# Bias folding in the residual stack: affine terms moved into the message table and output bias, with a runtime choice between two softplus forms

A Trainium2 kernel in raw Bass, reviewed for correctness before it was run.

## The reference

~~~python
import numpy as np
import jax
import jax.numpy as jnp
def _softmax(x, axis=-1):
    return jax.nn.softmax(x, axis=axis)
def _gelu(x):
    return jax.nn.gelu(x, approximate=True)
def _silu(x):
    return jax.nn.silu(x)
def _sigmoid(x):
    return jax.nn.sigmoid(x)
def _layernorm(x, axis=-1, eps=1e-05):
    m = jnp.mean(x, axis=axis, keepdims=True)
    v = jnp.var(x, axis=axis, keepdims=True)
    return (x - m) / jnp.sqrt(v + eps)
def _scatter_add(tgt, idx, src, axis=0):
    return tgt.at[idx].add(src)
def _segment_sum(src, seg, n):
    return jax.ops.segment_sum(src, seg, n)
kernel_name = 'mk_gnn_resnorm_d1_gnn_r64_6111ef'
def setup_inputs(seed: int=0):
    np.random.seed(seed)
    _w = jnp.asarray
    def _rec_inputs():
        import jax
        import jax.numpy as jnp
        _gk = jax.random.key(seed)
        x = -0.000202 + 1 * jax.random.normal(jax.random.fold_in(_gk, 1), (100000, 128), jnp.float32)
        src = jax.random.randint(jax.random.fold_in(_gk, 2), (25000,), 0, 100000, jnp.int32)
        dst = jnp.minimum((100000 * jax.random.uniform(jax.random.fold_in(_gk, 3), (25000,)) ** 2.0).astype(jnp.int32), 99999)
        _o = jnp.argsort(dst, stable=True)
        src = src[_o]
        dst = dst[_o]
        edge_attr_64 = jax.random.uniform(jax.random.fold_in(_gk, 12), (25000, 64), jnp.float32, 0.0, 1)
        return (x, src, dst, edge_attr_64)
    x, src, dst, edge_attr_64 = _rec_inputs()
    def _L0_gnn_setup():
        import jax, jax.numpy as jnp
        import numpy as np
        LN2 = 0.6931471805599453
        def ssp(x):
            return jax.nn.softplus(x) - LN2
        N_ATOMS, N_EDGES, K_RBF, F_DIM, N_RES = (50000, 10000, 64, 128, 3)
        key = jax.random.key(seed)
        ks = jax.random.split(key, 16)
        sF = 1.0 / np.sqrt(F_DIM)
        sK = 1.0 / np.sqrt(K_RBF)
        return {'x': jax.random.normal(ks[0], (N_ATOMS, F_DIM), jnp.float32), 'rbf': jax.random.uniform(ks[1], (N_EDGES, K_RBF), jnp.float32), 'idx_i': jnp.sort(jax.random.randint(ks[2], (N_EDGES,), 0, N_ATOMS, jnp.int64)), 'idx_j': jax.random.randint(ks[3], (N_EDGES,), 0, N_ATOMS, jnp.int64), 'W_k2f': jax.random.normal(ks[4], (K_RBF, F_DIM), jnp.float32) * sK, 'W_i': jax.random.normal(ks[5], (F_DIM, F_DIM), jnp.float32) * sF, 'b_i': jnp.zeros((F_DIM,), jnp.float32), 'W_j': jax.random.normal(ks[6], (F_DIM, F_DIM), jnp.float32) * sF, 'b_j': jnp.zeros((F_DIM,), jnp.float32), 'W_res1': jax.random.normal(ks[7], (N_RES, F_DIM, F_DIM), jnp.float32) * sF, 'b_res1': jnp.zeros((N_RES, F_DIM), jnp.float32), 'W_res2': jax.random.normal(ks[8], (N_RES, F_DIM, F_DIM), jnp.float32) * sF, 'b_res2': jnp.zeros((N_RES, F_DIM), jnp.float32), 'W_out': jax.random.normal(ks[9], (F_DIM, F_DIM), jnp.float32) * sF, 'b_out': jnp.zeros((F_DIM,), jnp.float32), 'u': jnp.ones((F_DIM,), jnp.float32)}
    _L0_gnn_all = _L0_gnn_setup()
    _L0_gnn_in = {k: v for k, v in _L0_gnn_all.items() if k in ('W_k2f', 'W_i', 'b_i', 'W_j', 'b_j', 'W_res1', 'b_res1', 'W_res2', 'b_res2', 'W_out', 'b_out', 'u')}
    del _L0_gnn_all
    return {'x': x, 'src': src, 'dst': dst, 'edge_attr_64': edge_attr_64, 'L0_gnn_W_k2f': _L0_gnn_in['W_k2f'], 'L0_gnn_W_i': _L0_gnn_in['W_i'], 'L0_gnn_b_i': _L0_gnn_in['b_i'], 'L0_gnn_W_j': _L0_gnn_in['W_j'], 'L0_gnn_b_j': _L0_gnn_in['b_j'], 'L0_gnn_W_res1': _L0_gnn_in['W_res1'], 'L0_gnn_b_res1': _L0_gnn_in['b_res1'], 'L0_gnn_W_res2': _L0_gnn_in['W_res2'], 'L0_gnn_b_res2': _L0_gnn_in['b_res2'], 'L0_gnn_W_out': _L0_gnn_in['W_out'], 'L0_gnn_b_out': _L0_gnn_in['b_out'], 'L0_gnn_u': _L0_gnn_in['u']}
def reference(x, src, dst, edge_attr_64, L0_gnn_W_k2f, L0_gnn_W_i, L0_gnn_b_i, L0_gnn_W_j, L0_gnn_b_j, L0_gnn_W_res1, L0_gnn_b_res1, L0_gnn_W_res2, L0_gnn_b_res2, L0_gnn_W_out, L0_gnn_b_out, L0_gnn_u):
    import jax
    import jax.numpy as jnp
    def _L0_gnn_ref(x, rbf, idx_i, idx_j, W_k2f, W_i, b_i, W_j, b_j, W_res1, b_res1, W_res2, b_res2, W_out, b_out, u):
        import jax, jax.numpy as jnp
        import numpy as np
        LN2 = 0.6931471805599453
        def ssp(x):
            return jax.nn.softplus(x) - LN2
        N_ATOMS, N_EDGES, K_RBF, F_DIM, N_RES = (50000, 10000, 64, 128, 3)
        n_atoms = x.shape[0]
        xa = ssp(x)
        g = rbf @ W_k2f
        xi = ssp(xa @ W_i + b_i)
        xj_feat = ssp(xa @ W_j + b_j)
        pxj = g * xj_feat[idx_j]
        xj = jax.ops.segment_sum(pxj, idx_i, num_segments=n_atoms)
        m = xi + xj
        for l in range(W_res1.shape[0]):
            y = ssp(m)
            m = m + (ssp(y @ W_res1[l] + b_res1[l]) @ W_res2[l] + b_res2[l])
        m = ssp(m)
        return u * x + (m @ W_out + b_out)
    x = _layernorm(x + _L0_gnn_ref(x, edge_attr_64, src, dst, L0_gnn_W_k2f, L0_gnn_W_i, L0_gnn_b_i, L0_gnn_W_j, L0_gnn_b_j, L0_gnn_W_res1, L0_gnn_b_res1, L0_gnn_W_res2, L0_gnn_b_res2, L0_gnn_W_out, L0_gnn_b_out, L0_gnn_u), axis=-1)
    return x
_drawn_inputs = setup_inputs
def setup_inputs(seed=0):
    import zlib
    import numpy as np
    out = dict(_drawn_inputs(seed))
    spreads = {'L0_gnn_b_i': (0.0, 0.555),
     'L0_gnn_b_j': (0.0, 0.8),
     'L0_gnn_b_res1': (0.0, 0.337),
     'L0_gnn_b_res2': (0.0, 0.1),
     'L0_gnn_b_out': (0.0, 0.1),
     'L0_gnn_u': (1.0, 0.2)}
    factors = {'edge_attr_64': 4.982}
    for name, (base, spread) in spreads.items():
        noise = np.random.default_rng([zlib.crc32(name.encode()), seed]).standard_normal(out[name].shape)
        drawn = base * np.exp(spread * noise) if base else spread * noise
        out[name] = jnp.asarray(drawn.astype(out[name].dtype))
    for name, factor in factors.items():
        out[name] = (out[name] * factor).astype(out[name].dtype)
    return out
~~~

## The kernel before

This version passed the check below.

~~~python
import math
import concourse.bass as bass
from concourse import mybir
from contextlib import ExitStack
F = 128
LN2 = math.log(2.0)
CAP = 40.0
EPS = 1e-5
def gnn_kernel(nc, x, src, dst, edge_attr, w_k2f, w_i, b_i, w_j, b_j, w_res1, b_res1, w_res2, b_res2,
               w_out, b_out, u, out):
    fp32 = mybir.dt.float32
    i32 = mybir.dt.int32
    u32 = mybir.dt.uint32
    ALU = mybir.AluOpType
    ACT = mybir.ActivationFunctionType
    N = x.shape[0]
    E, K = edge_attr.shape
    NRES = w_res1.shape[0]
    GROUP = 1024
    TILES = GROUP // 128
    HALF = 512
    PAIR = 2 * GROUP
    PAIRS = -(-N // PAIR)
    LAST = N - PAIR
    STEPS = 3 + 2 * NRES
    PER = 2 * STEPS
    EG = 512
    ET = EG // 128
    EGROUPS = -(-E // EG)
    TAIL = E - (EGROUPS - 1) * EG
    TAILP = TAIL // ET
    assert TAIL % ET == 0 and EGROUPS % 2 == 1
    DUMP = N + 1
    ZROWS = 22
    ZCHUNKS = -(-(DUMP + EG) // (128 * ZROWS))
    ACC_ROWS = 128 * ZROWS * ZCHUNKS
    acc = nc.dram_tensor("message_sums", (ACC_ROWS, F), fp32, kind="Internal").ap()
    acc_z = acc.rearrange("(p r) f -> p (r f)", p=128)
    ctx = ExitStack()
    with ctx:
        def sb(name, shape, dt=fp32):
            return ctx.enter_context(nc.sbuf_tensor(name, shape, dt))
        def sem(name):
            return ctx.enter_context(nc.semaphore(name))
        ident = sb("ident", [128, 128])
        negln2 = sb("negln2", [128, 128])
        ones_row = sb("ones_row", [1, 128])
        w1 = sb("w1", [128, NRES, F])
        w2 = sb("w2", [128, NRES, F])
        wi = sb("wi", [128, F])
        wj = sb("wj", [128, F])
        wo = sb("wo", [128, F])
        wk = sb("wk", [K, F])
        braw = sb("braw", [128, 1 + 2 * NRES])
        bias = sb("bias", [128, 2 + 2 * NRES])
        bj_raw = sb("bj_raw", [1, F])
        bj = sb("bj", [1, F])
        bo_raw = sb("bo_raw", [128, F])
        bo = sb("bo", [128, F])
        u1 = sb("u1", [128, F])
        zeros = sb("zeros", [128, ZROWS * F])
        dst_i = sb("dst_i", [128, EGROUPS * ET], i32)
        src_i = sb("src_i", [128, EGROUPS * ET], i32)
        src_f = sb("src_f", [128, EGROUPS * ET])
        dump_i = sb("dump_i", [128, EGROUPS * ET], i32)
        dump_f = sb("dump_f", [128, ET])
        diff_f = sb("diff_f", [128, EGROUPS * ET])
        mask = sb("mask", [128, ET, ET, 128])
        dst_now = sb("dst_now", [128, 2, ET], i32)
        xe = sb("xe", [128, 2, ET, F])
        attr = sb("attr", [128, 2, ET, K])
        srow = sb("srow", [128, 2, EG], i32)
        srow_tail = sb("srow_tail", [128, EG], i32)
        ee = sb("ee", [128, 2, EG])
        te = sb("te", [128, 2, EG])
        xaT = sb("xaT", [128, 2, EG])
        attrT = sb("attrT", [K, 2, EG])
        xjf = sb("xjf", [128, EG])
        pxj = sb("pxj", [128, 2, EG])
        same = sb("same", [128, 2, ET, ET, 128])
        cnt = sb("cnt", [128, 2, ET])
        sel = sb("sel", [128, ET])
        rows = sb("rows", [128, 2, ET], u32)
        comb = sb("comb", [128, 2, EG])
        x_nat = sb("x_nat", [128, 2, TILES, F])
        xj_nat = sb("xj_nat", [128, 2, TILES, F])
        z = sb("z", [128, 2, TILES, F])
        e = sb("e", [128, 2, GROUP])
        t = sb("t", [128, 2, GROUP])
        ug = sb("ug", [128, 2, GROUP])
        stats = sb("stats", [128, 2, TILES, 6])
        mv = sb("mv", [128, 2, TILES, 2])
        veps = sb("veps", [128, 2, TILES])
        mhalf = sb("mhalf", [128, TILES])
        minus1 = sb("minus1", [128, TILES])
        epsv = sb("epsv", [128, TILES])
        rstd = sb("rstd", [128, 2, TILES])
        nmr = sb("nmr", [128, 2, TILES])
        ps = ctx.enter_context(nc.psum_tensor("ps", [128, 8, 512], fp32))
        s_w = sem("weights_loaded")
        s_idx = sem("indices_loaded")
        s_pad = sem("padding_set")
        s_const = sem("constants_made")
        s_cdve = sem("constants_dve")
        s_bps = sem("bias_sums_ready")
        s_bias = sem("biases_ready")
        s_zero = sem("zeros_ready")
        s_zf = sem("table_zeroed")
        s_ga = [sem("gathered_even"), sem("gathered_odd")]
        s_la = [sem("edge_loads_even"), sem("edge_loads_odd")]
        s_pass = sem("pool_passed")
        s_dpass = sem("vector_passed")
        s_now = sem("gather_indices_ready")
        s_xT = sem("edge_xT")
        s_aT = sem("edge_attrT")
        s_aTs = sem("edge_attrT_sbuf")
        s_ex = sem("edge_exp")
        s_ln = sem("edge_ln")
        s_xa = sem("edge_xa_ready")
        s_J = sem("edge_J_ready")
        s_G = sem("edge_G_ready")
        s_ex2 = sem("edge_exp2")
        s_ln2 = sem("edge_ln2")
        s_xjf = sem("edge_xjf")
        s_px = sem("edge_pxj_ready")
        s_same = sem("edge_same_ready")
        s_sel = sem("edge_sel")
        s_rows = sem("edge_rows_ready")
        s_D = sem("edge_D_ready")
        s_comb = sem("edge_comb_ready")
        s_sc = sem("scattered")
        s_x = [sem("x_loaded_A"), sem("x_loaded_B")]
        s_xj = [sem("xj_loaded_A"), sem("xj_loaded_B")]
        s_pe = sem("product_ready")
        s_exp = sem("exp_ready")
        s_log = sem("log_ready")
        s_min = sem("capped")
        s_u = sem("softplus_ready")
        s_o = sem("output_product_ready")
        s_z = sem("z_ready")
        s_st = sem("stats_ready")
        s_mv = sem("mean_var_ready")
        s_xm = sem("x_times_u")
        s_xu = sem("x_part_ready")
        s_ve = sem("var_eps")
        s_rs = sem("rstd_ready")
        s_nm = sem("shift_ready")
        s_norm = sem("normalised")
        s_out = [sem("stored_A"), sem("stored_B")]
        block = ctx.enter_context(nc.Block())
        NW = 12 * 16
        def bank(s, q):
            return 4 * q + (2 if s % 2 else 0)
        def edges(engine, step):
            step(0, 0, True, False, False)
            step(0, 1, True, True, False)
            with engine.Fori(1, EGROUPS // 2) as k:
                step(k, 0, True, True, True)
                step(k, 1, True, True, True)
            k = EGROUPS // 2
            step(k, 0, True, True, True)
            step(k, 1, False, True, True)
            step(k + 1, 0, False, False, True)
        @block.sync
        def _(sp):
            full = (EGROUPS - 1) * EG
            sp.wait_ge(s_pad, 1)
            for dram, tile in ((dst, dst_i), (src, src_i)):
                with nc.allow_non_contiguous_dma(reason="one row of four indices per partition and group"):
                    sp.dma_start(tile[:, 0:(EGROUPS - 1) * ET].rearrange("p (g j) -> p g j", j=ET),
                                 dram[0:full].rearrange("(g p j) -> p g j", p=128, j=ET)).then_inc(s_idx, 16)
                    sp.dma_start(tile[0:TAILP, (EGROUPS - 1) * ET:EGROUPS * ET],
                                 dram[full:E].rearrange("(p j) -> p j", j=ET)).then_inc(s_idx, 16)
            def load_edges(g, k, p, tail=False):
                if not tail:
                    sp.dma_start(attr[:, p, :, :],
                                 edge_attr[bass.ds(g * EG, EG), :].rearrange("(p j) c -> p j c", j=ET)
                                 ).then_inc(s_la[p], 16)
                    sp.dma_start(srow[:, p, :],
                                 src[bass.ds(g * EG, EG)].rearrange("(o e) -> o e", o=1)
                                 .to_broadcast((128, EG))).then_inc(s_la[p], 16)
                else:
                    sp.dma_start(attr[0:TAILP, p, :, :],
                                 edge_attr[full:E, :].rearrange("(p j) c -> p j c", j=ET)).then_inc(s_la[p], 16)
                    sp.dma_start(srow_tail[:, 0:TAIL],
                                 src[full:E].rearrange("(o e) -> o e", o=1)
                                 .to_broadcast((128, TAIL))).then_inc(s_la[p], 16)
            load_edges(0, 0, 0)
            load_edges(1, 0, 1)
            sp.dma_start(wi[:, :], w_i).then_inc(s_w, 16)
            sp.dma_start(wj[:, :], w_j).then_inc(s_w, 16)
            sp.dma_start(wo[:, :], w_out).then_inc(s_w, 16)
            sp.dma_start(wk[:, :], w_k2f).then_inc(s_w, 16)
            sp.dma_start(w1[:, :, :], w_res1.rearrange("l k f -> k l f")).then_inc(s_w, 16)
            sp.dma_start(w2[:, :, :], w_res2.rearrange("l k f -> k l f")).then_inc(s_w, 16)
            with nc.allow_non_contiguous_dma(reason="bias columns, once"):
                sp.dma_start(braw[:, 0:1], b_i.rearrange("(f o) -> f o", o=1)).then_inc(s_w, 16)
                sp.dma_start(braw[:, 1:1 + NRES], b_res1.rearrange("l f -> f l")).then_inc(s_w, 16)
                sp.dma_start(braw[:, 1 + NRES:1 + 2 * NRES], b_res2.rearrange("l f -> f l")).then_inc(s_w, 16)
            sp.dma_start(bj_raw[:, :], b_j.rearrange("(o f) -> o f", o=1)).then_inc(s_w, 16)
            sp.dma_start(bo_raw[:, :], b_out.rearrange("(o f) -> o f", o=1).to_broadcast((128, F))).then_inc(s_w, 16)
            sp.dma_start(u1[:, :], u.rearrange("(o f) -> o f", o=1).to_broadcast((128, F))).then_inc(s_w, 16)
            def load_x(base, q):
                sp.dma_start(x_nat[:, q, :, :], x[bass.ds(base + q * GROUP, GROUP), :]
                             .rearrange("(p j) f -> p j f", j=TILES)).then_inc(s_x[q], 16)
            def load_xj(base, q):
                sp.dma_start(xj_nat[:, q, :, :], acc[bass.ds(base + q * GROUP, GROUP), :]
                             .rearrange("(p j) f -> p j f", j=TILES)).then_inc(s_xj[q], 16)
            sp.wait_ge(s_zero, 1)
            with sp.Fori(0, ZCHUNKS) as c:
                sp.dma_start(acc_z[:, bass.ds(c * (ZROWS * F), ZROWS * F)], zeros[:, :]).then_inc(s_zf, 16)
            with sp.Fori(1, EGROUPS // 2) as k:
                for p in range(2):
                    sp.wait_ge(s_aT, 2 * k + p - 1)
                    sp.wait_ge(s_same, 2 * k + p - 1)
                    load_edges(2 * k + p, k, p)
            k = EGROUPS // 2
            sp.wait_ge(s_aT, 2 * k - 1)
            sp.wait_ge(s_same, 2 * k - 1)
            load_edges(None, k, 0, tail=True)
            load_x(0, 0)
            load_x(0, 1)
            sp.wait_ge(s_sc, EGROUPS * ET * 16)
            load_xj(0, 0)
            load_xj(0, 1)
            def store(i, base, q):
                sp.wait_ge(s_norm, 2 * i + q + 1)
                sp.dma_start(out[bass.ds(base + q * GROUP, GROUP), :].rearrange("(p j) f -> p j f", j=TILES),
                             z[:, q, :, :]).then_inc(s_out[q], 16)
            def pair(i, base_next, base_before):
                if base_before is not None:
                    store(i - 1, base_before, 0)
                    store(i - 1, base_before, 1)
                for q in range(2):
                    sp.wait_ge(s_xm, 2 * i + q + 1)
                    sp.wait_ge(s_pe, 2 * (PER * i + q) + 2)
                    load_x(base_next, q)
                for q in range(2):
                    sp.wait_ge(s_pe, 2 * (PER * i + 4 + q) + 2)
                    load_xj(base_next, q)
            pair(0, PAIR, None)
            with sp.Fori(1, PAIRS - 2) as i:
                pair(i, (i + 1) * PAIR, (i - 1) * PAIR)
            pair(PAIRS - 2, LAST, (PAIRS - 3) * PAIR)
            store(PAIRS - 2, (PAIRS - 2) * PAIR, 0)
            store(PAIRS - 2, (PAIRS - 2) * PAIR, 1)
            sp.wait_ge(s_out[0], 16 * (PAIRS - 1))
            sp.wait_ge(s_out[1], 16 * (PAIRS - 1))
            store(PAIRS - 1, LAST, 0)
            store(PAIRS - 1, LAST, 1)
            sp.wait_ge(s_out[0], 16 * PAIRS)
            sp.wait_ge(s_out[1], 16 * PAIRS)
        @block.gpsimd
        def _(pool):
            nc.gpsimd.memset(dst_i[:, (EGROUPS - 1) * ET:], 0)
            nc.gpsimd.memset(srow_tail[:, :], N)
            nc.gpsimd.memset(src_i[:, (EGROUPS - 1) * ET:], N).then_inc(s_pad, 1)
            nc.gpsimd.memset(zeros[:, :], 0.0).then_inc(s_zero, 1)
            nc.gpsimd.memset(ident[:, :], 0.0).then_inc(s_const, 1)
            nc.gpsimd.memset(negln2[:, :], -LN2)
            nc.gpsimd.memset(ones_row[:, :], 1.0)
            nc.gpsimd.memset(mhalf[:, :], -0.5)
            nc.gpsimd.memset(minus1[:, :], -1.0)
            nc.gpsimd.memset(epsv[:, :], EPS)
            nc.gpsimd.memset(mask[:, :, :, :], 1.0).then_inc(s_const, 1)
            nc.gpsimd.iota(dump_i[:, :].rearrange("p (g j) -> p g j", j=ET), pattern=[[0, EGROUPS], [128, ET]],
                           base=DUMP, channel_multiplier=1)
            pool.wait_ge(s_const, 1)
            nc.gpsimd.affine_select(out=ident[:, :], in_=ident[:, :], compare_op=ALU.not_equal, fill=1.0, base=0,
                                    pattern=[[-1, 128]], channel_multiplier=1)
            pool.wait_ge(s_const, 2)
            for j in range(ET):
                last = nc.gpsimd.affine_select(out=mask[:, j, :, :], in_=mask[:, j, :, :], compare_op=ALU.is_ge,
                                               fill=0.0, base=j, pattern=[[-1, ET], [-ET, 128]],
                                               channel_multiplier=ET)
            last.then_inc(s_const, 1)
            pool.wait_ge(s_idx, 64)
            def gather(g, p):
                nc.gpsimd.tensor_copy(dst_now[:, p, :], dst_i[:, bass.ds(g * ET, ET)]).then_inc(s_now, 1)
                pool.wait_ge(s_now, g + 1)
                pool.sem_inc(s_pass, 1)
                for j in range(ET):
                    nc.gpsimd.indirect_dma_start(
                        out=xe[:, p, j, :], out_offset=None, in_=x,
                        in_offset=bass.IndirectOffsetOnAxis(ap=dst_now[:, p, j:j + 1], axis=0)
                    ).then_inc(s_ga[p], 16)
            gather(0, 0)
            def step(k, p, front, mid, back):
                g = 2 * k + p
                if front and not (isinstance(k, int) and k == EGROUPS // 2):
                    if not (isinstance(g, int) and g == 0):
                        pool.wait_ge(s_xT, g)
                    gather(g + 1, (p + 1) % 2)
                if back:
                    c = g - 2
                    pool.wait_ge(s_zf, 16 * ZCHUNKS)
                    pool.wait_ge(s_comb, c + 1)
                    if not (isinstance(c, int) and c == 0):
                        pool.wait_ge(s_sc, 16 * ET * c)
                    pool.sem_inc(s_pass, 1)
                    for j in range(ET):
                        nc.gpsimd.indirect_dma_start(
                            out=acc, out_offset=bass.IndirectOffsetOnAxis(ap=rows[:, p, j:j + 1], axis=0),
                            in_=comb[:, p, j * F:(j + 1) * F], in_offset=None,
                            compute_op=ALU.add).then_inc(s_sc, 16)
            edges(pool, step)
            def x_part(i, q):
                pool.wait_ge(s_x[q], 16 * (i + 1))
                if not (isinstance(i, int) and i == 0):
                    pool.wait_ge(s_out[q], 16 * i)
                nc.gpsimd.tensor_tensor(out=z[:, q, :, :], in0=x_nat[:, q, :, :],
                                        in1=u1[:, :].unsqueeze(1).to_broadcast((128, TILES, F)),
                                        op=ALU.mult).then_inc(s_xm, 1)
                pool.wait_ge(s_xm, 2 * i + q + 1)
                nc.gpsimd.tensor_tensor(out=z[:, q, :, :], in0=z[:, q, :, :],
                                        in1=bo[:, :].unsqueeze(1).to_broadcast((128, TILES, F)),
                                        op=ALU.add).then_inc(s_xu, 1)
            def normalise(i, q):
                n = 2 * i + q + 1
                pool.wait_ge(s_const, 3)
                pool.wait_ge(s_mv, n)
                nc.gpsimd.tensor_tensor(out=veps[:, q, :], in0=mv[:, q, :, 1], in1=epsv[:, :],
                                        op=ALU.add).then_inc(s_ve, 1)
                pool.wait_ge(s_ve, n)
                nc.gpsimd.tensor_tensor(out=rstd[:, q, :], in0=veps[:, q, :], in1=mhalf[:, :],
                                        op=ALU.pow).then_inc(s_rs, 1)
                pool.wait_ge(s_rs, n)
                nc.gpsimd.tensor_tensor(out=nmr[:, q, :], in0=mv[:, q, :, 0], in1=rstd[:, q, :],
                                        op=ALU.mult).then_inc(s_nm, 1)
                pool.wait_ge(s_nm, 2 * n - 1)
                nc.gpsimd.tensor_tensor(out=nmr[:, q, :], in0=nmr[:, q, :], in1=minus1[:, :],
                                        op=ALU.mult).then_inc(s_nm, 1)
                pool.wait_ge(s_nm, 2 * n)
                pool.sem_inc(s_pass, 1)
                for j in range(TILES):
                    last = nc.gpsimd.tensor_scalar(z[:, q, j, :], z[:, q, j, :], rstd[:, q, j:j + 1],
                                                   nmr[:, q, j:j + 1], ALU.mult, ALU.add)
                last.then_inc(s_norm, 1)
            pool.wait_ge(s_bias, 1)
            x_part(0, 0)
            x_part(0, 1)
            with pool.Fori(1, PAIRS) as i:
                normalise(i - 1, 0)
                normalise(i - 1, 1)
                x_part(i, 0)
                x_part(i, 1)
            normalise(PAIRS - 1, 0)
            normalise(PAIRS - 1, 1)
        @block.scalar
        def _(act):
            nc.scalar.preload_act_table_set("natural_log_exp_and_others")
            def step(k, p, front, mid, back):
                g = 2 * k + p
                if front:
                    act.wait_ge(s_xT, g + 1)
                    if not (isinstance(g, int) and g == 0):
                        act.wait_ge(s_ln, g)
                    nc.scalar.activation(ee[:, 0, :], ps[:, p, :], ACT.Exp).then_inc(s_ex, 1)
                    act.wait_ge(s_ex, g + 1)
                    if not (isinstance(g, int) and g == 0):
                        act.wait_ge(s_xa, g)
                    nc.scalar.activation(te[:, 0, :], ee[:, 0, :], ACT.Ln, bias=1.0).then_inc(s_ln, 1)
                if mid:
                    m, pm = g - 1, (p + 1) % 2
                    act.wait_ge(s_J, m + 1)
                    if not (isinstance(m, int) and m == 0):
                        act.wait_ge(s_ln2, m)
                    nc.scalar.activation(ee[:, 1, :], ps[:, 2 + pm, :], ACT.Exp).then_inc(s_ex2, 1)
                    act.wait_ge(s_ex2, m + 1)
                    if not (isinstance(m, int) and m == 0):
                        act.wait_ge(s_xjf, m)
                    nc.scalar.activation(te[:, 1, :], ee[:, 1, :], ACT.Ln, bias=1.0).then_inc(s_ln2, 1)
            edges(act, step)
            act.wait_ge(s_bias, 1)
            def softplus(i, s, q):
                n = PER * i + 2 * s + q
                lo = bank(s, q)
                for h in range(2):
                    act.wait_ge(s_pe, 2 * n + h + 1)
                    kw = {} if s == 0 else {"bias": bias[:, s - 1:s]}
                    nc.scalar.activation(e[:, q, h * HALF:(h + 1) * HALF], ps[:, lo + h, :], ACT.Exp,
                                         **kw).then_inc(s_exp, 1)
                for h in range(2):
                    act.wait_ge(s_exp, 2 * n + h + 1)
                    nc.scalar.activation(t[:, q, h * HALF:(h + 1) * HALF], e[:, q, h * HALF:(h + 1) * HALF],
                                         ACT.Ln, bias=1.0).then_inc(s_log, 1)
            with act.Fori(0, PAIRS) as i:
                for s in range(STEPS):
                    for q in range(2):
                        softplus(i, s, q)
        @block.vector
        def _(dve):
            dve.wait_ge(s_w, NW)
            nc.vector.tensor_scalar(u1[:, :], u1[:, :], 1.0, None, ALU.add)
            dve.wait_ge(s_idx, 64)
            nc.vector.tensor_copy(src_f[:, :], src_i[:, :]).then_inc(s_cdve, 1)
            dve.wait_ge(s_const, 3)
            nc.vector.tensor_copy(dump_f[:, :], dump_i[:, 0:ET])
            dve.wait_ge(s_cdve, 1)
            nc.vector.tensor_tensor(out=diff_f[:, :], in0=src_f[:, :], in1=dump_i[:, :],
                                    op=ALU.subtract).then_inc(s_cdve, 1)
            dve.wait_ge(s_cdve, 2)
            dve.wait_ge(s_bps, 1)
            nc.vector.tensor_tensor(out=bias[:, 0:1], in0=ps[:, 7, 0:1], in1=braw[:, 0:1], op=ALU.add)
            nc.vector.memset(bias[:, 1:2], -LN2).then_inc(s_cdve, 1)
            nc.vector.tensor_tensor(out=bj[:, :], in0=ps[0:1, 7, 128:256], in1=bj_raw[:, :], op=ALU.add)
            nc.vector.tensor_tensor(out=bo[:, :], in0=ps[:, 7, 256:384], in1=bo_raw[:, :], op=ALU.add)
            for l in range(NRES):
                nc.vector.tensor_tensor(out=bias[:, 2 + 2 * l:3 + 2 * l], in0=ps[:, 7, 1 + l:2 + l],
                                        in1=braw[:, 1 + l:2 + l], op=ALU.add)
                dve.wait_ge(s_cdve, 3 + l)
                nc.vector.scalar_tensor_tensor(out=bias[:, 3 + 2 * l:4 + 2 * l],
                                               in0=ps[:, 7, 1 + NRES + l:2 + NRES + l],
                                               scalar=braw[:, 1 + NRES + l:2 + NRES + l],
                                               in1=bias[:, 1 + 2 * l:2 + 2 * l],
                                               op0=ALU.add, op1=ALU.add).then_inc(s_cdve, 1)
            dve.wait_ge(s_cdve, 3 + NRES)
            nc.vector.tensor_copy(bias[:, 0:1], bias[:, 0:1]).then_inc(s_bias, 1)
            def step(k, p, front, mid, back):
                g = 2 * k + p
                if front:
                    dve.wait_ge(s_aT, g + 1)
                    nc.vector.tensor_copy(attrT[:, p, :], ps[0:K, 4, :]).then_inc(s_aTs, 1)
                    dve.wait_ge(s_ln, g + 1)
                    nc.vector.scalar_tensor_tensor(out=xaT[:, p, :], in0=te[:, 0, :], scalar=CAP,
                                                   in1=ps[:, p, :], op0=ALU.min, op1=ALU.max).then_inc(s_xa, 1)
                if mid:
                    m, pm = g - 1, (p + 1) % 2
                    km = (m - pm) // 2 if isinstance(m, int) else (k if pm == 0 else k - 1)
                    dve.wait_ge(s_la[pm], 32 * (km + 1))
                    targets = srow_tail[:, :] if isinstance(m, int) and m == EGROUPS - 1 else srow[:, pm, :]
                    for j in range(ET):
                        col = 4 * m + j
                        last = nc.vector.scalar_tensor_tensor(
                            out=same[:, pm, j, :, :],
                            in0=targets.rearrange("p (c j) -> p j c", j=ET),
                            scalar=src_f[:, bass.ds(col, 1)], in1=mask[:, j, :, :],
                            op0=ALU.is_equal, op1=ALU.mult, accum_out=cnt[:, pm, j:j + 1])
                    last.then_inc(s_same, 1)
                if back:
                    c = g - 2
                    dve.wait_ge(s_D, c + 1)
                    nc.vector.tensor_copy(comb[:, p, :], ps[:, 6, :]).then_inc(s_comb, 1)
                if mid:
                    dve.wait_ge(s_same, m + 1)
                    nc.vector.scalar_tensor_tensor(out=sel[:, :], in0=cnt[:, pm, :], scalar=1.0,
                                                   in1=diff_f[:, bass.ds(4 * m, ET)],
                                                   op0=ALU.is_equal, op1=ALU.mult).then_inc(s_sel, 1)
                    dve.wait_ge(s_ln2, m + 1)
                    nc.vector.scalar_tensor_tensor(out=xjf[:, :], in0=te[:, 1, :], scalar=CAP,
                                                   in1=ps[:, 2 + pm, :], op0=ALU.min,
                                                   op1=ALU.max).then_inc(s_xjf, 1)
                    dve.wait_ge(s_sel, m + 1)
                    if not (isinstance(m, int) and m < 2):
                        dve.wait_ge(s_sc, 16 * ET * (m - 1))
                    nc.vector.tensor_tensor(out=rows[:, pm, :], in0=sel[:, :], in1=dump_f[:, :],
                                            op=ALU.add).then_inc(s_rows, 1)
                    dve.wait_ge(s_xjf, m + 1)
                    dve.wait_ge(s_G, m + 1)
                    nc.vector.scalar_tensor_tensor(out=pxj[:, pm, :], in0=xjf[:, :], scalar=-LN2,
                                                   in1=ps[:, 5, :], op0=ALU.add,
                                                   op1=ALU.mult).then_inc(s_px, 1)
            edges(dve, step)
            def softplus(i, s, q):
                n = PER * i + 2 * s + q
                lo = bank(s, q)
                if s == 0:
                    if not (isinstance(i, int) and i == 0):
                        dve.wait_ge(s_o, 2 * (2 * (i - 1) + q) + 2)
                    for h in range(2):
                        dve.wait_ge(s_log, 2 * n + h + 1)
                        half = slice(h * HALF, (h + 1) * HALF)
                        nc.vector.scalar_tensor_tensor(out=ug[:, q, half], in0=t[:, q, half], scalar=CAP,
                                                       in1=ps[:, lo + h, :], op0=ALU.min,
                                                       op1=ALU.max).then_inc(s_u, 1)
                    return
                nm = (PER - 2) * i + 2 * (s - 1) + q
                for h in range(2):
                    dve.wait_ge(s_log, 2 * n + h + 1)
                    half = slice(h * HALF, (h + 1) * HALF)
                    nc.vector.tensor_scalar(t[:, q, half], t[:, q, half], CAP, None, ALU.min).then_inc(s_min, 1)
                for h in range(2):
                    half = slice(h * HALF, (h + 1) * HALF)
                    dve.wait_ge(s_min, 2 * nm + h + 1)
                    nc.vector.scalar_tensor_tensor(out=ug[:, q, half], in0=ps[:, lo + h, :],
                                                   scalar=bias[:, s - 1:s], in1=t[:, q, half],
                                                   op0=ALU.add, op1=ALU.max).then_inc(s_u, 1)
            def finish(i, q):
                n = 2 * i + q
                dve.wait_ge(s_xu, n + 1)
                for h in range(2):
                    dve.wait_ge(s_o, 2 * n + h + 1)
                    zh = z[:, q, 4 * h:4 * h + 4, :]
                    nc.vector.tensor_tensor(out=zh, in0=ps[:, 4 * q + 2 + h, :].rearrange("p (j f) -> p j f", f=F),
                                            in1=zh, op=ALU.add).then_inc(s_z, 1)
                for h in range(2):
                    dve.wait_ge(s_z, 2 * n + h + 1)
                    for j in range(4 * h, 4 * h + 4):
                        last = nc.vector.bn_stats(stats[:, q, j, :], z[:, q, j, :])
                last.then_inc(s_st, 1)
                dve.wait_ge(s_st, n + 1)
                dve.sem_inc(s_dpass, 1)
                for j in range(TILES):
                    last = nc.vector.bn_aggr(mv[:, q, j, :], stats[:, q, j, :])
                last.then_inc(s_mv, 1)
            def pair(i, first=False):
                for q in range(2):
                    softplus(i, 0, q)
                    if not first:
                        finish(i - 1, q)
                for s in range(1, STEPS):
                    for q in range(2):
                        softplus(i, s, q)
            pair(0, first=True)
            with dve.Fori(1, PAIRS) as i:
                pair(i)
            finish(PAIRS - 1, 0)
            finish(PAIRS - 1, 1)
        @block.tensor
        def _(pe):
            pe.wait_ge(s_w, NW)
            pe.wait_ge(s_const, 3)
            cols = [wi[:, :]] + [w1[:, l, :] for l in range(NRES)] + [w2[:, l, :] for l in range(NRES)]
            for c, w in enumerate(cols):
                nc.tensor.matmul(ps[:, 7, c:c + 1], w, negln2[:, 0:1], start=True, stop=True)
            nc.tensor.matmul(ps[:, 7, 128:256], negln2[:, :], wj[:, :], start=True, stop=True)
            nc.tensor.matmul(ps[:, 7, 256:384], negln2[:, :], wo[:, :], start=True, stop=True).then_inc(s_bps, 1)
            pe.wait_ge(s_bias, 1)
            def step(k, p, front, mid, back):
                g = 2 * k + p
                if front:
                    pe.wait_ge(s_ga[p], 16 * ET * (k + 1))
                    pe.wait_ge(s_la[p], 32 * (k + 1))
                    if not (isinstance(g, int) and g == 0):
                        pe.wait_ge(s_aTs, g)
                    for j in range(ET):
                        last = nc.tensor.transpose(ps[:, p, j * 128:(j + 1) * 128], xe[:, p, j, :], ident[:, :])
                    last.then_inc(s_xT, 1)
                    for j in range(ET):
                        last = nc.tensor.transpose(ps[0:K, 4, j * 128:(j + 1) * 128], attr[:, p, j, :], ident[:, :])
                    last.then_inc(s_aT, 1)
                if back:
                    c = g - 2
                    pe.wait_ge(s_px, c + 1)
                    pe.wait_ge(s_same, c + 1)
                    if not (isinstance(c, int) and c == 0):
                        pe.wait_ge(s_comb, c)
                    for j in range(ET):
                        for jj in range(ET):
                            last = nc.tensor.matmul(ps[:, 6, j * F:(j + 1) * F], same[:, p, jj, j, :],
                                                    pxj[:, p, jj * F:(jj + 1) * F],
                                                    start=(jj == 0), stop=(jj == ET - 1))
                    last.then_inc(s_D, 1)
                if mid:
                    m, pm = g - 1, (p + 1) % 2
                    pe.wait_ge(s_xa, m + 1)
                    for j in range(ET):
                        o = ps[:, 2 + pm, j * F:(j + 1) * F]
                        nc.tensor.matmul(o, xaT[:, pm, j * 128:(j + 1) * 128], wj[:, :], start=True, stop=False)
                        last = nc.tensor.matmul(o, ones_row[:, :], bj[:, :], start=False, stop=True)
                    last.then_inc(s_J, 1)
                    pe.wait_ge(s_aTs, m + 1)
                    for j in range(ET):
                        last = nc.tensor.matmul(ps[:, 5, j * F:(j + 1) * F], attrT[:, pm, j * 128:(j + 1) * 128],
                                                wk[:, :], start=True, stop=True)
                    last.then_inc(s_G, 1)
            edges(pe, step)
            pe.wait_ge(s_comb, EGROUPS)
            def layer(i, s, q):
                n = PER * i + 2 * s + q
                lo = bank(s, q)
                if s == 0:
                    pe.wait_ge(s_x[q], 16 * (i + 1))
                    if not (isinstance(i, int) and i == 0):
                        pe.wait_ge(s_u, 2 * (n - 2) + 2)
                    for h in range(2):
                        for j in range(4):
                            last = nc.tensor.transpose(ps[:, lo + h, j * 128:(j + 1) * 128],
                                                       x_nat[:, q, 4 * h + j, :], ident[:, :])
                        last.then_inc(s_pe, 1)
                    return
                if s == 1 and not (isinstance(i, int) and i == 0):
                    pe.wait_ge(s_z, 2 * (2 * (i - 1) + q) + 2)
                if s == 2:
                    pe.wait_ge(s_xj[q], 16 * (i + 1))
                    for h in range(2):
                        for j in range(4):
                            nc.tensor.matmul(ps[:, lo + h, j * 128:(j + 1) * 128], xj_nat[:, q, 4 * h + j, :],
                                             ident[:, :], is_transpose=True, start=(j == 0), stop=True,
                                             skip_group_check=True)
                w = (wi[:, :] if s == 1 else ident[:, :] if s == 2 else
                     w1[:, (s - 3) // 2, :] if s % 2 else w2[:, (s - 4) // 2, :])
                for h in range(2):
                    pe.wait_ge(s_u, 2 * (n - 2) + h + 1)
                    nc.tensor.matmul(ps[:, lo + h, :], w, ug[:, q, h * HALF:(h + 1) * HALF],
                                     start=bool(s % 2), stop=True,
                                     skip_group_check=not s % 2).then_inc(s_pe, 1)
            def output(i, q):
                n = PER * i + 2 * (STEPS - 1) + q
                for h in range(2):
                    pe.wait_ge(s_u, 2 * n + h + 1)
                    for j in range(4):
                        c = 4 * h + j
                        last = nc.tensor.matmul(ps[:, 4 * q + 2 + h, j * F:(j + 1) * F],
                                                ug[:, q, c * 128:(c + 1) * 128], wo[:, :], start=True, stop=True)
                    last.then_inc(s_o, 1)
            def pair(i, first=False):
                for q in range(2):
                    layer(i, 0, q)
                    if not first:
                        output(i - 1, q)
                for s in range(1, STEPS):
                    for q in range(2):
                        layer(i, s, q)
            pair(0, first=True)
            with pe.Fori(1, PAIRS) as i:
                pair(i)
            output(PAIRS - 1, 0)
            output(PAIRS - 1, 1)
_INS = ['x', 'src', 'dst', 'edge_attr_64', 'L0_gnn_W_k2f', 'L0_gnn_W_i', 'L0_gnn_b_i', 'L0_gnn_W_j', 'L0_gnn_b_j',
        'L0_gnn_W_res1', 'L0_gnn_b_res1', 'L0_gnn_W_res2', 'L0_gnn_b_res2', 'L0_gnn_W_out', 'L0_gnn_b_out',
        'L0_gnn_u']
def kernel(**inputs):
    import numpy as _np
    import concourse.bacc as _bacc
    from concourse import mybir as _mybir
    from concourse.bass_utils import run_bass_kernel_spmd as _run
    nc = _bacc.Bacc("TRN2", target_bir_lowering=False, num_devices=1)
    arrays, args = {}, []
    for name in _INS:
        a = _np.ascontiguousarray(inputs[name])
        arrays[f"in_{name}_dram"] = a
        args.append(nc.dram_tensor(f"in_{name}_dram", a.shape, _mybir.dt.from_np(a.dtype), kind="ExternalInput").ap())
    shape = inputs['x'].shape
    args.append(nc.dram_tensor("out_0_dram", shape, _mybir.dt.float32, kind="ExternalOutput").ap())
    gnn_kernel(nc, *args)
    r = _run(nc, [arrays], core_ids=[0])
    return r.results[0]["out_0_dram"]
~~~

## The change

Each biased softplus now yields softplus(z) − b, so the vector engine no longer adds the bias in the main loop. The missing b − ln 2 is carried into the next layer's bias, into the initial rows of the message table and into the output bias, through a short chain between the tensor and vector engines at start-up. When every folded bias is small, ScalarE computes ln(exp(p) + exp(−b)) and one vector instruction per half finishes the step. A flag computed on the chip selects this short form, and otherwise a form that is safe for large biases runs.

~~~diff
--- before.py
+++ after.py
@@ -4,8 +4,9 @@
 from contextlib import ExitStack
 F = 128
 LN2 = math.log(2.0)
 CAP = 40.0
+LIMIT = 16.0
 EPS = 1e-5
 def gnn_kernel(nc, x, src, dst, edge_attr, w_k2f, w_i, b_i, w_j, b_j, w_res1, b_res1, w_res2, b_res2,
                w_out, b_out, u, out):
     fp32 = mybir.dt.float32
@@ -52,8 +53,15 @@
         wo = sb("wo", [128, F])
         wk = sb("wk", [K, F])
         braw = sb("braw", [128, 1 + 2 * NRES])
         bias = sb("bias", [128, 2 + 2 * NRES])
+        less = sb("less", [128, 1 + 2 * NRES])
+        expb = sb("expb", [128, 2 + 2 * NRES])
+        dmat = sb("dmat", [128, 128])
+        bi_raw = sb("bi_raw", [128, F])
+        amax = sb("amax", [128, 1])
+        gmax = sb("gmax", [1, 1])
+        flag = sb("flag", [1, 1], i32)
         bj_raw = sb("bj_raw", [1, F])
         bj = sb("bj", [1, F])
         bo_raw = sb("bo_raw", [128, F])
         bo = sb("bo", [128, F])
@@ -102,9 +110,12 @@
         s_pad = sem("padding_set")
         s_const = sem("constants_made")
         s_cdve = sem("constants_dve")
         s_bps = sem("bias_sums_ready")
+        s_less = sem("bias_inputs_ready")
+        s_bv = sem("bias_chain")
         s_bias = sem("biases_ready")
+        s_eb = sem("exp_bias_ready")
         s_zero = sem("zeros_ready")
         s_zf = sem("table_zeroed")
         s_ga = [sem("gathered_even"), sem("gathered_odd")]
         s_la = [sem("edge_loads_even"), sem("edge_loads_odd")]
@@ -147,9 +158,9 @@
         s_nm = sem("shift_ready")
         s_norm = sem("normalised")
         s_out = [sem("stored_A"), sem("stored_B")]
         block = ctx.enter_context(nc.Block())
-        NW = 12 * 16
+        NW = 13 * 16
         def bank(s, q):
             return 4 * q + (2 if s % 2 else 0)
         def edges(engine, step):
             step(0, 0, True, False, False)
@@ -198,8 +209,9 @@
                 sp.dma_start(braw[:, 1:1 + NRES], b_res1.rearrange("l f -> f l")).then_inc(s_w, 16)
                 sp.dma_start(braw[:, 1 + NRES:1 + 2 * NRES], b_res2.rearrange("l f -> f l")).then_inc(s_w, 16)
             sp.dma_start(bj_raw[:, :], b_j.rearrange("(o f) -> o f", o=1)).then_inc(s_w, 16)
             sp.dma_start(bo_raw[:, :], b_out.rearrange("(o f) -> o f", o=1).to_broadcast((128, F))).then_inc(s_w, 16)
+            sp.dma_start(bi_raw[:, :], b_i.rearrange("(o f) -> o f", o=1).to_broadcast((128, F))).then_inc(s_w, 16)
             sp.dma_start(u1[:, :], u.rearrange("(o f) -> o f", o=1).to_broadcast((128, F))).then_inc(s_w, 16)
             def load_x(base, q):
                 sp.dma_start(x_nat[:, q, :, :], x[bass.ds(base + q * GROUP, GROUP), :]
                              .rearrange("(p j) f -> p j f", j=TILES)).then_inc(s_x[q], 16)
@@ -254,9 +266,8 @@
         def _(pool):
             nc.gpsimd.memset(dst_i[:, (EGROUPS - 1) * ET:], 0)
             nc.gpsimd.memset(srow_tail[:, :], N)
             nc.gpsimd.memset(src_i[:, (EGROUPS - 1) * ET:], N).then_inc(s_pad, 1)
-            nc.gpsimd.memset(zeros[:, :], 0.0).then_inc(s_zero, 1)
             nc.gpsimd.memset(ident[:, :], 0.0).then_inc(s_const, 1)
             nc.gpsimd.memset(negln2[:, :], -LN2)
             nc.gpsimd.memset(ones_row[:, :], 1.0)
             nc.gpsimd.memset(mhalf[:, :], -0.5)
@@ -371,24 +382,34 @@
                         act.wait_ge(s_xjf, m)
                     nc.scalar.activation(te[:, 1, :], ee[:, 1, :], ACT.Ln, bias=1.0).then_inc(s_ln2, 1)
             edges(act, step)
             act.wait_ge(s_bias, 1)
-            def softplus(i, s, q):
+            nc.scalar.activation(expb[:, :], bias[:, :], ACT.Exp, scale=-1.0).then_inc(s_eb, 1)
+            act.wait_ge(s_eb, 1)
+            large = act.value_load(flag[0:1, 0:1], min_val=0, max_val=1)
+            def softplus(i, s, q, short):
                 n = PER * i + 2 * s + q
                 lo = bank(s, q)
+                biased = s not in (0, 2)
                 for h in range(2):
                     act.wait_ge(s_pe, 2 * n + h + 1)
-                    kw = {} if s == 0 else {"bias": bias[:, s - 1:s]}
+                    kw = {"bias": bias[:, s - 1:s]} if biased and not short else {}
                     nc.scalar.activation(e[:, q, h * HALF:(h + 1) * HALF], ps[:, lo + h, :], ACT.Exp,
                                          **kw).then_inc(s_exp, 1)
+                one = expb[:, s - 1:s] if biased and short else 1.0
                 for h in range(2):
                     act.wait_ge(s_exp, 2 * n + h + 1)
                     nc.scalar.activation(t[:, q, h * HALF:(h + 1) * HALF], e[:, q, h * HALF:(h + 1) * HALF],
-                                         ACT.Ln, bias=1.0).then_inc(s_log, 1)
-            with act.Fori(0, PAIRS) as i:
-                for s in range(STEPS):
-                    for q in range(2):
-                        softplus(i, s, q)
+                                         ACT.Ln, bias=one).then_inc(s_log, 1)
+            def all_pairs(short):
+                with act.Fori(0, PAIRS) as i:
+                    for s in range(STEPS):
+                        for q in range(2):
+                            softplus(i, s, q, short)
+            with act.If(large == 0):
+                all_pairs(short=True)
+            with act.Else():
+                all_pairs(short=False)
         @block.vector
         def _(dve):
             dve.wait_ge(s_w, NW)
             nc.vector.tensor_scalar(u1[:, :], u1[:, :], 1.0, None, ALU.add)
@@ -399,24 +420,42 @@
             dve.wait_ge(s_cdve, 1)
             nc.vector.tensor_tensor(out=diff_f[:, :], in0=src_f[:, :], in1=dump_i[:, :],
                                     op=ALU.subtract).then_inc(s_cdve, 1)
             dve.wait_ge(s_cdve, 2)
+            nb = [0]
+            def chained(instruction):
+                instruction.then_inc(s_bv, 1)
+                nb[0] += 1
+                dve.wait_ge(s_bv, nb[0])
             dve.wait_ge(s_bps, 1)
-            nc.vector.tensor_tensor(out=bias[:, 0:1], in0=ps[:, 7, 0:1], in1=braw[:, 0:1], op=ALU.add)
-            nc.vector.memset(bias[:, 1:2], -LN2).then_inc(s_cdve, 1)
-            nc.vector.tensor_tensor(out=bj[:, :], in0=ps[0:1, 7, 128:256], in1=bj_raw[:, :], op=ALU.add)
+            nc.vector.tensor_tensor(out=bj[:, :], in0=ps[0:1, 7, 384:512], in1=bj_raw[:, :], op=ALU.add)
+            chained(nc.vector.tensor_tensor(out=bias[:, 0:1], in0=ps[:, 7, 0:1], in1=braw[:, 0:1], op=ALU.add))
+            chained(nc.vector.scalar_tensor_tensor(out=bi_raw[:, :], in0=ps[:, 7, 128:256], scalar=-LN2,
+                                                   in1=bi_raw[:, :], op0=ALU.add, op1=ALU.add))
+            nc.vector.tensor_copy(zeros[:, :].rearrange("p (r f) -> p r f", f=F),
+                                  bi_raw[:, :].unsqueeze(1).to_broadcast((128, ZROWS, F))).then_inc(s_zero, 1)
+            chained(nc.vector.memset(bias[:, 1:2], 0.0))
+            for l in range(NRES):
+                for half, raw in ((0, 1 + l), (1, 1 + NRES + l)):
+                    c = 1 + 2 * l + half
+                    nc.vector.tensor_scalar(less[:, c:c + 1], bias[:, c:c + 1], -LN2, None, ALU.add).then_inc(s_less, 1)
+                    dve.wait_ge(s_bps, 1 + c)
+                    if half == 0:
+                        chained(nc.vector.tensor_tensor(out=bias[:, c + 1:c + 2], in0=ps[:, 7, c:c + 1],
+                                                        in1=braw[:, raw:raw + 1], op=ALU.add))
+                    else:
+                        chained(nc.vector.scalar_tensor_tensor(out=bias[:, c + 1:c + 2], in0=ps[:, 7, c:c + 1],
+                                                               scalar=braw[:, raw:raw + 1], in1=bias[:, c - 1:c],
+                                                               op0=ALU.add, op1=ALU.add))
+            c = 1 + 2 * NRES
+            chained(nc.vector.tensor_reduce(out=amax[:, :], in_=bias[:, :], axis=mybir.AxisListType.X, op=ALU.max,
+                                            apply_absolute_value=True))
+            nc.vector.tensor_scalar(dmat[:, :], negln2[:, :], bias[:, c:c + 1], None, ALU.add).then_inc(s_less, 1)
+            dve.wait_ge(s_bps, 1 + c)
             nc.vector.tensor_tensor(out=bo[:, :], in0=ps[:, 7, 256:384], in1=bo_raw[:, :], op=ALU.add)
-            for l in range(NRES):
-                nc.vector.tensor_tensor(out=bias[:, 2 + 2 * l:3 + 2 * l], in0=ps[:, 7, 1 + l:2 + l],
-                                        in1=braw[:, 1 + l:2 + l], op=ALU.add)
-                dve.wait_ge(s_cdve, 3 + l)
-                nc.vector.scalar_tensor_tensor(out=bias[:, 3 + 2 * l:4 + 2 * l],
-                                               in0=ps[:, 7, 1 + NRES + l:2 + NRES + l],
-                                               scalar=braw[:, 1 + NRES + l:2 + NRES + l],
-                                               in1=bias[:, 1 + 2 * l:2 + 2 * l],
-                                               op0=ALU.add, op1=ALU.add).then_inc(s_cdve, 1)
-            dve.wait_ge(s_cdve, 3 + NRES)
-            nc.vector.tensor_copy(bias[:, 0:1], bias[:, 0:1]).then_inc(s_bias, 1)
+            chained(nc.vector.tensor_reduce(out=gmax[:, :], in_=ps[0:1, 7, 384:512], axis=mybir.AxisListType.X,
+                                            op=ALU.max))
+            nc.vector.tensor_scalar(flag[:, :], gmax[:, :], LIMIT, None, ALU.is_gt).then_inc(s_bias, 1)
             def step(k, p, front, mid, back):
                 g = 2 * k + p
                 if front:
                     dve.wait_ge(s_aT, g + 1)
@@ -460,32 +499,33 @@
                     nc.vector.scalar_tensor_tensor(out=pxj[:, pm, :], in0=xjf[:, :], scalar=-LN2,
                                                    in1=ps[:, 5, :], op0=ALU.add,
                                                    op1=ALU.mult).then_inc(s_px, 1)
             edges(dve, step)
-            def softplus(i, s, q):
+            dve.wait_ge(s_bias, 1)
+            def softplus(i, s, q, short):
                 n = PER * i + 2 * s + q
                 lo = bank(s, q)
-                if s == 0:
-                    if not (isinstance(i, int) and i == 0):
-                        dve.wait_ge(s_o, 2 * (2 * (i - 1) + q) + 2)
+                if s == 0 and not (isinstance(i, int) and i == 0):
+                    dve.wait_ge(s_o, 2 * (2 * (i - 1) + q) + 2)
+                if short or s in (0, 2):
                     for h in range(2):
                         dve.wait_ge(s_log, 2 * n + h + 1)
                         half = slice(h * HALF, (h + 1) * HALF)
                         nc.vector.scalar_tensor_tensor(out=ug[:, q, half], in0=t[:, q, half], scalar=CAP,
                                                        in1=ps[:, lo + h, :], op0=ALU.min,
                                                        op1=ALU.max).then_inc(s_u, 1)
                     return
-                nm = (PER - 2) * i + 2 * (s - 1) + q
+                nm = (PER - 4) * i + 2 * (s - 1 - (s > 2)) + q
                 for h in range(2):
                     dve.wait_ge(s_log, 2 * n + h + 1)
                     half = slice(h * HALF, (h + 1) * HALF)
-                    nc.vector.tensor_scalar(t[:, q, half], t[:, q, half], CAP, None, ALU.min).then_inc(s_min, 1)
+                    nc.vector.tensor_scalar(t[:, q, half], t[:, q, half], CAP, bias[:, s - 1:s], ALU.min,
+                                            ALU.subtract).then_inc(s_min, 1)
                 for h in range(2):
                     half = slice(h * HALF, (h + 1) * HALF)
                     dve.wait_ge(s_min, 2 * nm + h + 1)
-                    nc.vector.scalar_tensor_tensor(out=ug[:, q, half], in0=ps[:, lo + h, :],
-                                                   scalar=bias[:, s - 1:s], in1=t[:, q, half],
-                                                   op0=ALU.add, op1=ALU.max).then_inc(s_u, 1)
+                    nc.vector.tensor_tensor(out=ug[:, q, half], in0=ps[:, lo + h, :], in1=t[:, q, half],
+                                            op=ALU.max).then_inc(s_u, 1)
             def finish(i, q):
                 n = 2 * i + q
                 dve.wait_ge(s_xu, n + 1)
                 for h in range(2):
@@ -502,30 +542,41 @@
                 dve.sem_inc(s_dpass, 1)
                 for j in range(TILES):
                     last = nc.vector.bn_aggr(mv[:, q, j, :], stats[:, q, j, :])
                 last.then_inc(s_mv, 1)
-            def pair(i, first=False):
+            def pair(i, short, first=False):
                 for q in range(2):
-                    softplus(i, 0, q)
+                    softplus(i, 0, q, short)
                     if not first:
                         finish(i - 1, q)
                 for s in range(1, STEPS):
                     for q in range(2):
-                        softplus(i, s, q)
-            pair(0, first=True)
-            with dve.Fori(1, PAIRS) as i:
-                pair(i)
+                        softplus(i, s, q, short)
+            def all_pairs(short):
+                pair(0, short, first=True)
+                with dve.Fori(1, PAIRS) as i:
+                    pair(i, short)
+            large = dve.value_load(flag[0:1, 0:1], min_val=0, max_val=1)
+            with dve.If(large == 0):
+                all_pairs(short=True)
+            with dve.Else():
+                all_pairs(short=False)
             finish(PAIRS - 1, 0)
             finish(PAIRS - 1, 1)
         @block.tensor
         def _(pe):
             pe.wait_ge(s_w, NW)
             pe.wait_ge(s_const, 3)
-            cols = [wi[:, :]] + [w1[:, l, :] for l in range(NRES)] + [w2[:, l, :] for l in range(NRES)]
-            for c, w in enumerate(cols):
-                nc.tensor.matmul(ps[:, 7, c:c + 1], w, negln2[:, 0:1], start=True, stop=True)
-            nc.tensor.matmul(ps[:, 7, 128:256], negln2[:, :], wj[:, :], start=True, stop=True)
-            nc.tensor.matmul(ps[:, 7, 256:384], negln2[:, :], wo[:, :], start=True, stop=True).then_inc(s_bps, 1)
+            nc.tensor.matmul(ps[:, 7, 0:1], wi[:, :], negln2[:, 0:1], start=True, stop=True)
+            nc.tensor.matmul(ps[:, 7, 128:256], negln2[:, :], wi[:, :], start=True, stop=True)
+            nc.tensor.matmul(ps[:, 7, 384:512], negln2[:, :], wj[:, :], start=True, stop=True).then_inc(s_bps, 1)
+            for c in range(1, 1 + 2 * NRES):
+                pe.wait_ge(s_less, c)
+                w = w1[:, (c - 1) // 2, :] if c % 2 else w2[:, (c - 1) // 2, :]
+                nc.tensor.matmul(ps[:, 7, c:c + 1], w, less[:, c:c + 1], start=True, stop=True).then_inc(s_bps, 1)
+            pe.wait_ge(s_less, 1 + 2 * NRES)
+            nc.tensor.matmul(ps[:, 7, 256:384], dmat[:, :], wo[:, :], start=True, stop=True)
+            nc.tensor.matmul(ps[0:1, 7, 384:512], amax[:, :], ident[:, :], start=True, stop=True).then_inc(s_bps, 1)
             pe.wait_ge(s_bias, 1)
             def step(k, p, front, mid, back):
                 g = 2 * k + p
                 if front:
~~~

## The check

The check is the build for the chip, then a run in the instruction-level simulator with its race detector on. The run must end, and the outputs must be finite and agree with the reference within bounds. The ways it can end:

A. it passes
B. a data race: two accesses to the same memory (SBUF, PSUM or DRAM) that nothing orders, a PSUM bank conflict among them
C. a semaphore race: a wait that different increments can meet, or an increment or clear that is not ordered with a wait and can change what the wait sees
D. deadlock or hang: instructions wait on each other for ever, whether the build finds the cycle, the simulator stops, or the run times out
E. NaN or inf turns up in an output or on the way
F. wrong values: finite, but they differ from the reference by more than the check allows
G. a read of memory that was never written or still holds another tile's data, or an access out of bounds
H. the build refuses the kernel: no space, an operand or instruction that the hardware rules do not allow, or a check of the builder such as low-precision accumulation
I. the chip stops the program with an error

## The review, before the run

**Algebra.** With p the PSUM value, the short form gives ln(e^p + e^−b) = softplus(p+b) − b. The long form gives min(t,CAP) − b, then max with p, which is the same quantity.
- Step 1 leaves out `bias[0]` − ln 2. The table rows hold `ps[:, 7, 128:256]` − LN2 + b_i, which is exactly that value per feature, so PSUM at step 2 is m itself. `memset(bias[:, 1:2], 0.0)` and the unbiased treatment of `s in (0, 2)` agree.
- The chain `less[c] = bias[c] − LN2`, `bias[c+1] = W.T·less[c] + b` adds `bias[c-1]` on the W_res2 half, matching PSUM accumulation into the even bank.
- `dmat` (`bias[7]` − ln 2) through `wo` repairs the output bias.

**Start-up semaphores.**
- `s_w`: 6 matrices, 3 braw pieces, bj, bo, bi and u make 13 loads, so `NW = 13 * 16` is right.
- `s_bps`: 1 after the first three matmuls, 1+c after column c (c = 1..6), then 8. DVE waits for 1, 1+c and 8.
- `s_less`: 1..6 from the columns and 7 from `dmat`. PE waits for c, then 7.
- `s_bv` is incremented and awaited by DVE alone, in straight-line code.
- `s_zero` now comes from DVE, which needs only `s_w`, `s_idx`, `s_const` and `s_bps`. SP issues all those loads before `sp.wait_ge(s_zero, 1)`, so there is no cycle.

**PSUM bank 7.** PE and DVE alternate strictly. Each DVE read is `chained`, or precedes a chained instruction, before the `s_less` increment that admits the next PE write. Columns 384:512 are reused for the transposed `amax` only after `s_less` reaches 7, long after `bj` was read. A later start=True clears written-bits but not data (the Trainium skill, PSUM page). The old code already relied on this within the same bank.

**Start-up data.**
- `bias` columns 0..7 are all written before `amax` and `expb` read them. `less[:, 0]` is never written and never read.
- `negln2` is covered by `s_const` ≥ 3, and `bi_raw` to `zeros` by the chain.
- `bo`, `bj` and `flag` all precede the `s_bias` increment in DVE order. Every consumer waits for `s_bias`, including DVE itself before `value_load`.

**Main loop.**
- Both branches give the same `s_exp`, `s_log` and `s_u` counts, so PE needs no knowledge of the branch.
- `s_min` exists only in the long branch. Seven steps times two q give 14 = `PER - 4` per trip. `s - 1 - (s > 2)` maps 1,3,4..8 to 0..6, so those waits are exact.
- `ug` half h is overwritten only after `s_log` for that half, which follows the PE read through `s_pe`. At s = 0 `s_o` protects it.
- `t` is rewritten only after `s_u` has let PE start the next layer.
- DVE reads bank lo+h after both ScalarE Exp reads, because Ln is issued after them. PE returns to that bank only after that step's own `s_u`.

**Numerics.** Weights scale as 1/√128, so column sums have unit spread and folded biases should reach roughly 5. The flag is therefore 0 and the short branch runs. The argument of Ln is at least e^−b, safely positive. A Ln result above CAP is handled as before by CAP and max with p. With |b| ≤ 16, −b never meets the cap of 40 wrongly.

**Space.** SBUF use is about 137 KB per partition, well below the usable space.

**Least trusted place.** The builder surface deserves the least trust: `act.If(large == 0)` with `act.Else()`, `value_load` on ScalarE and VectorE, and `apply_absolute_value=True` on `tensor_reduce`. None of these appears in the earlier version, so a refused argument or control-flow form is the main risk. The data flow around them is ordered: `flag` is int32 0/1, guarded by `s_bias` on both engines, and both engines read the same value.

Chances: A 82%, B 4%, C 2%, D 2%, E 1%, F 3%, G 1%, H 5%, I 0%.

Forecast: A

## The result

The version passed the check.

## Which parts matter

Each of these was run through the same check:

- the change without its part at lines 258 to 390 (from `nc.gpsimd.memset(zeros[:, :], 0.0).then_inc(s_zero, 1)`) of the kernel before: failed with a data race ("RaceCondition: Single-core race (core 0) / WRITE(zeros) without proper synchronization with prior op READ(zeros) that updates table_zeroed to 160, but this WRITE only waited on table_zeroed >= 0. The prior op is SDMA packets on HWDGE queue of SP (qSPDynamicHW) engines 0,1,2,3,4,5,6,7,8,9,10,11,12,13,14,15 (#30 on engine 0). / Prior Instruction I-84 :  SP DMACopy out=[dt.float32@message_sums_set:R[SP_tmp_82][[101376, 128], [1, 2816]], R64[SP_bcreg1_lo:SP_bcreg1_hi]] in=[dt.float32@zeros_set:[[2816, 128], [1, 2816]], R64[SP_bcreg1_lo:SP_bcreg1_hi]] queue=q")

## Why

The pass shows that the build, the race detector and the comparison accepted the kernel for one input set. The one run with a part left out shows one hand-over that is load-bearing. The rest is reasoning from the code.

**The fill tile `zeros`.** After the change this tile no longer holds zeros. It holds the row of `bias[0]` − ln 2 that every message-table row starts from. VectorE writes it with `nc.vector.tensor_copy(zeros[:, :]...).then_inc(s_zero, 1)`. SP waits with `sp.wait_ge(s_zero, 1)` and then issues the table DMAs.

That wait is sufficient only because the Pool line `nc.gpsimd.memset(zeros[:, :], 0.0).then_inc(s_zero, 1)` was removed. With that part of the change left out, Pool's increment alone satisfies the wait. SP then reads the tile while VectorE is still going to write it.

The run reports exactly this. WRITE(zeros) conflicts with a DMA read that takes `table_zeroed` to 160, and the write waited only on 0. One DMA adds 16, so 160 is the tenth of the ZCHUNKS = 36 fills. The left-out part also covers the ScalarE rewrite. The race came first, so that run says nothing about the rewrite.

**The bias chain.** The chain crosses between PE and VectorE once per column.
- PE waits `pe.wait_ge(s_less, c)` before column c, and VectorE waits `dve.wait_ge(s_bps, 1 + c)` after it.
- `s_less` reaches 6 from the columns and 7 from `dmat`. `s_bps` reaches 1, then 7, then 8.
- `chained` makes VectorE wait for its own `s_bv` before the column just written is read. The Trainium skill, page "VectorE: DVE Perf Modes", reports that a fresh `[P,1]` result used as the next instruction's scalar operand was read stale with no semaphore between the two.

Dropping the `s_less` or the `s_bps` wait of a column would let that column be read before it is complete (not run).

**Reuse of bank 7, columns 384 to 512.** The columns first hold the sums for `bj`, then the transposed `amax`. The read for `bj` is the first VectorE instruction after `dve.wait_ge(s_bps, 1)`. PE rewrites the columns only after `s_less` reaches 7.

**Two branches, one set of counts.** PE and SP do not know which branch runs. In both branches each step and q gives two increments of `s_exp`, two of `s_log` and two of `s_u`. `s_min` counts only in the long branch. There seven steps with two q give 14 = `PER - 4` pairs of increments per trip, and `s - 1 - (s > 2)` numbers them 0 to 6. Leaving the old `PER - 2` would ask for increments that never come (not run).

ScalarE and VectorE must also take the same side. Both load `flag` after waiting for `s_bias`, and the instruction that writes `flag` carries that increment.

**Numbers.** In the short form t = ln(e^p + e^−b) = softplus(p + b) − b. For b = −16, t exceeds CAP = 40 only when p is about 40 or more. There t − p is about e^−24, so the later max with p restores the value. For b = −40, t would always be at least 40 and the cap would clip it. `LIMIT = 16.0` keeps that case out of the short form.

**Not settled.** No output shows the value of `flag`. One input set runs one branch only, so the other was built but not executed. That the short one ran is an estimate from the weight scale.

## On a chip

The short form sends every biased value through an Exp table and a Ln table, and the skill's ScalarE page gives a measured Exp error of up to 165 ULP for inputs in [1,2) on trn2; nothing shown says whether the simulator models these tables. Whichever branch the flag did not select was not exercised in the simulator, which follows from the code, and no chip run is shown for either branch.

## The review in hindsight

The forecast was right. The steps that decided it were the count of `s_bps`, `s_less` and `s_min` against their waits, and the finding that both branches give the same `s_exp`, `s_log` and `s_u` counts.

One real gap concerns `zeros`. The review wrote "`s_zero` now comes from DVE" and then argued only that no cycle arises. It did not say that removing the Pool increment is what makes `sp.wait_ge(s_zero, 1)` mean the new contents. The left-out run shows this to be a place where the change is fragile.

"The flag is therefore 0 and the short branch runs" is a plausible estimate stated as a fact; no output shows it. The builder surface named as least trusted was accepted by the build.

## What to carry to other kernels

When the writer of a buffer moves to another engine, look for the old writer's increment on the same semaphore. If it survives, a wait for one can be met early, and the run with the old memset restored failed with a race on exactly that buffer. A semaphore's value vouches for a buffer's contents only if the awaited value cannot be reached without an increment that comes after the final write.
